# A change to a kernel

A Trainium2 kernel in Tile. Each change is traced through the code before it is run; then its result is given, and at the end why.

## The inputs

From the reference program:

~~~python
kernel_name = 'mk_seq_preln_d1_jaxref_r4_b75da5'
~~~

The reference program's inputs, by name, type and shape:

~~~text
L0_attn_x: float32 [4, 2048, 256]
L0_attn_Wq: float32 [256, 256]
L0_attn_bq: float32 [256]
L0_attn_Wk: float32 [256, 256]
L0_attn_bk: float32 [256]
L0_attn_Wv: float32 [256, 256]
L0_attn_bv: float32 [256]
L0_attn_Wo: float32 [256, 256]
L0_attn_bo: float32 [256]
L0_attn_prior_lambda: float32 []
L0_ffn_wqkv: float32 [2, 256, 1536]
L0_ffn_q_scale: float32 [2, 64]
L0_ffn_k_scale: float32 [2, 64]
L0_ffn_wo: float32 [2, 512, 256]
L0_ffn_ln_g: float32 [2, 256]
L0_ffn_ln_b: float32 [2, 256]
L0_ffn_w1: float32 [2, 256, 1364]
L0_ffn_b1: float32 [2, 1364]
L0_ffn_w2: float32 [2, 682, 256]
L0_ffn_b2: float32 [2, 256]
~~~

## The kernel

This version passes the check below. Parts that the changes do not touch are left out, as marked.

~~~python
from contextlib import ExitStack
from functools import partial
import numpy as np
import concourse.bass as bass
import concourse.tile as tile
from concourse import mybir
from concourse._compat import with_exitstack
F32 = mybir.dt.float32
F32R = mybir.dt.float32r
BF16 = mybir.dt.bfloat16
AF = mybir.ActivationFunctionType
ALU = mybir.AluOpType
AX = mybir.AxisListType
PSUM = bass.MemoryType.PSUM
DRAM = bass.MemoryType.DRAM
P = 128
SHIFT = (0, 112), (112, P - 1)
D = 256
B, N = 4, 2048
NC = N // P
QT = 512
NQT = N // QT
NH, HD = 16, 16
VS = HD + 1
VW = NH * VS + 16
K1 = 3 * HD
HALF = P // 2
# ... lines 28 to 42 stand in the diff
INNER = LH * LD
HID = 682
FULL = HID // P
TAIL = HID - FULL * P
TB = 64
NB = 2 * FULL + 1
EPS = 1e-5
SLOTS, FETCH_AT = 32, -70
AT = {
    "spread": (-20, -11, -8),
    "product": (-1, 5, 22),
# ... lines 54 to 89 left out
    for at in (0, 2 * P):
# ... lines 91 to 102 left out
    half = np.arange(0, LD, 2, dtype=np.float32)
# ... lines 104 to 112 left out
class Timetable:
    def __init__(self):
        self.runs = {}
        self.slot = 0
    def put(self, slot, piece):
        self.runs.setdefault(slot, []).append(piece)
    def add(self, gen, start, stride=1):
        def piece():
            steps = next(gen, self)
            if steps is not self:
                self.put(self.slot + (steps or stride), piece)
        self.put(start, piece)
    def run(self, until=None):
        while self.runs and (until is None or self.slot < until):
            for piece in self.runs.pop(self.slot, []):
# ... lines 128 to 152 left out
):
    nc = tc.nc
    batches = x.shape[0]
    cp = ctx.enter_context(tc.tile_pool(name="const", bufs=1))
    small = ctx.enter_context(tc.tile_pool(name="small", bufs=4))
    dp = ctx.enter_context(tc.tile_pool(name="dram", bufs=1, space=DRAM))
# ... lines 159 to 164 left out
    lw, b1s, b2s, tables = [], [], [], []
    for l in range(DEPTH):
        w = {key: [P, 2, 2 * INNER] for key in "qkv"}
        w["wo"] = [P, 2, 4 * D]
        w["w1"] = [P, 2, 2 * NB * P]
        w["w2"] = [P, 2, (FULL + 1) * D]
        lw.append({key: dp.tile(v, F32, tag=f"{key}{l}", name=f"{key}{l}") for key, v in w.items()})
# ... lines 172 to 178 stand in the diff
            for _ in range(3):
                yield
        def staged(width, name):
            return wp.tile([P, width], F32, tag="s", name=f"s_{name}")
        def store(s, dst, at, name):
            width = s.shape[1]
            h = wp.tile([P, width], F32R, tag="h", name=f"h_{name}", bufs=1)
            low = wp.tile([P, width], F32R, tag="l", name=f"l_{name}", bufs=1)
            nc.gpsimd.tensor_copy(h, s)
            nc.gpsimd.tensor_tensor(low, s, h.bitcast(F32), ALU.subtract)
            yield from landing()
            load(dst[:, 0, at : at + width], h.bitcast(F32))
            load(dst[:, 1, at : at + width], low.bitcast(F32))
        for l in range(DEPTH):
# ... lines 193 to 196 left out
            lb = wp.tile([P, 2, 2], F32, tag="lb", name=f"lb{l}")
            sc = wp.tile([P, 2, LD], F32, tag="sc", name=f"sc{l}")
# ... lines 199 to 214 left out
            for i, key in enumerate("qkv"):
                for k in range(2):
# ... lines 217 to 221 left out
                    yield from landing()
                    yield from store(s, w[key], k * INNER, name)
                    yield
            for i in range(2):
# ... lines 226 to 230 left out
                yield from landing()
                yield from store(s, w["wo"], 2 * i * D, f"wo{l}{i}")
                yield
            half = LD // 2
            for c in range(0, NC, 2):
# ... lines 236 to 239 left out
                yield from landing()
# ... lines 241 to 251 left out
                yield from landing()
                load(tables[l][:, c : c + 2], tb)
                yield
            for k in range(2):
                rows = l_w1[l, k * P : (k + 1) * P, :]
                for at, n in ((0, 3), (3, 2), (FULL, 3), (FULL + 3, 2), (2 * FULL, 1)):
                    name = f"w1{l}{k}{at}"
                    s = staged(n * P, name)
                    if n > 1:
                        i, first = divmod(at, FULL)
                        first = i * HID + first * P
                        load(s, rows[:, first : first + n * P])
# ... lines 264 to 267 left out
                    for _ in range(3):
                        yield from landing()
                    yield from on_pe()
                    ps = psum(f"b1_{name}")
                    for i in range(n):
                        nc.tensor.matmul(
                            ps[:, i : i + 1], s[:, i * P : (i + 1) * P], lb[:, 1, k : k + 1],
                            start=True, stop=True,
# ... lines 276 to 281 stand in the diff
                    yield
            for i in range(0, FULL + 1, 2):
                name = f"w2{l}{i}"
                s = staged(2 * D, name)
                n = min(2, FULL - i)
                load(
                    s[:, : n * D].rearrange("p (k f) -> p k f", f=D),
# ... lines 289 to 294 left out
                yield from landing()
                yield from store(s, w["w2"], i * D, name)
# ... lines 297 to 300 left out
    def norm_stats(parts, name, pinned=False):
        n = len(parts)
        mv = small.tile([P, n, 2], F32, tag=f"mv{n}", name=f"mv_{name}")
        for i, pieces in enumerate(parts):
            st = small.tile([P, len(pieces), 6], F32, tag=f"st{len(pieces)}", name=f"st_{name}_{i}")
            for j, piece in enumerate(pieces):
                stats = nc.vector.bn_stats(st[:, j, :], piece)
                if pinned:
                    tc.keep_in_program_order(stats)
            nc.vector.bn_aggr(mv[:, i, :], st)
        var = small.tile([P, n], F32, tag=f"var{n}", name=f"var_{name}")
        nc.vector.tensor_copy(var, mv[:, :, 1])
        rstd = small.tile([P, n], F32, tag=f"rstd{n}", name=f"rstd_{name}")
        inverse_root(rstd, var, EPS, ALU.add)
        return mv, rstd
# ... lines 316 to 330 stand in the diff
        return rows(t)[4 * g * P : (4 * g + 4) * P, :].rearrange("(c p) d -> p c d", p=P)
    def kept(key):
        return [
            dp.tile([NC, P, D], F32, tag=f"{key}{b}", name=f"{key}{b}") for b in range(batches)
        ]
    x1s, fs = kept("x1"), [kept(f"f{l}") for l in range(DEPTH)]
    def attention():
        with ExitStack() as es:
            lp = es.enter_context(tc.tile_pool(name="lw", bufs=2))
            qp = es.enter_context(tc.tile_pool(name="ap", bufs=2))
            vp = es.enter_context(tc.tile_pool(name="av", bufs=1))
            ep = es.enter_context(tc.tile_pool(name="ae", bufs=8))
            kp = es.enter_context(tc.tile_pool(name="ak", bufs=1))
# ... lines 344 to 354 stand in the diff
                t = xp.tile([P, 4, D], F32, tag="x", name=f"x{b}_{g}")
                queue.dma_start(t, chunks(x[b].rearrange("(c p) d -> c p d", p=P), g))
                return t
            x_first = hp.tile([P, NC, D], F32, tag="oall", name="x_first")
            def load_first(g):
                nc.sync.dma_start(
                    x_first[:, 4 * g : 4 * g + 4], group(x[0].rearrange("(c p) d -> c p d", p=P), g)
                )
            lead_in = es.enter_context(ExitStack())
            lead_in.enter_context(
# ... lines 365 to 378 left out
            def split_w(i):
                s = staged_w.pop(i)
# ... lines 381 to 394 left out
            scratch_v = {b: dp.tile([NC, P, VW], F32, tag=f"sv{b}", name=f"sv{b}") for b in range(1, batches)}
# ... lines 396 to 404 left out
            def other_operands():
                q1.extend(operand(f"q1{i}", QT) for i in range(2, Q_BUFS))
                q2.append(operand("q20", N // 2))
                k2.extend(operand(f"k2{i}", QT, 1.0) for i in range(Q_BUFS))
                k1.append(operand("k11", N // 2))
                kds.append(operand("kd1", QT))
                q2.append(operand("q21", N // 2))
            k2, q2 = [], []
            ins = {}
            def first_stats(g):
# ... lines 415 to 421 left out
                nc.vector.tensor_scalar(var, mv[:, :, 1], EPS, None, ALU.add)
# ... lines 423 to 426 left out
            def first_scaled(g, eng):
                scaled(eng, x_first[:, 4 * g : 4 * g + 4], *ins.pop(g))
            stacks = [
                [
                    [dp.tile([8, K1, N], F32, tag=f"sm{i}{m}{b}", name=f"sm{i}{m}_{b}") for m in range(2)]
                    for i in range(2)
                ]
                for b in range(batches)
            ]
            stacks_d = [
                [dp.tile([8, K1, N // 2], F32, tag=f"sd{m}{b}", name=f"sd{m}_{b}") for m in range(2)]
# ... lines 438 to 448 stand in the diff
            def normed(b, g, xt):
                mv = small.tile([P, 4, 2], F32, tag="mv4", name=f"mv_a{b}_{g}")
                for i in range(4):
                    st = small.tile([P, 1, 6], F32, tag="st1", name=f"st_a{b}_{g}_{i}")
                    nc.vector.bn_stats(st[:, 0, :], xt[:, i])
                    nc.vector.bn_aggr(mv[:, i, :], st)
# ... lines 455 to 457 left out
                nc.vector.tensor_scalar(var, mv[:, :, 1], EPS, None, ALU.add)
# ... lines 459 to 465 left out
                yield from turned(b, g, xt)
            def scaled(eng, xt, neg, rstd):
                for i in range(4):
                    eng.tensor_scalar(
                        xt[:, i], xt[:, i], neg[:, i : i + 1], rstd[:, i : i + 1], ALU.add, ALU.mult
                    )
            def turned(b, g, xt):
# ... lines 473 to 476 left out
                for k in range(2):
                    yield from on_pe()
                    ps = psum(f"xt_{b}_{g}_{k}")
                    for i in range(4):
                        nc.tensor.transpose(
                            ps[:, i * P : (i + 1) * P], xt[:, i, k * P : (k + 1) * P], ident
                        )
                    yield from behind()
# ... lines 485 to 490 stand in the diff
                        stack[:, at * HD : (at + 1) * HD, cols],
                        part[a],
                    )
            def f32r_parts(part, full, name):
                nc.gpsimd.tensor_copy(part[:, 0], full)
                nc.gpsimd.tensor_tensor(part[:, 1], full, part[:, 0].bitcast(F32), ALU.subtract)
            def project_qk(b, i, m, g, given=None):
                name = f"{b}_{i}_{m}_{g}"
                yield from on_pe()
# ... lines 500 to 510 stand in the diff
                    nc.scalar.activation(given[0], ps, AF.Identity, bias=bias)
                    nc.vector.scalar_tensor_tensor(
# ... lines 513 to 521 stand in the diff
                    return
                part = qp.tile([P, 2, QT], F32R, tag="part", name=f"part_{name}", bufs=PART)
                f32r_parts(part, full, name)
                fillers.put(
                    fillers.slot + 4,
                    partial(
                        store, nc.sync, stacks[b][i][m], slice(g * QT, (g + 1) * QT),
# ... lines 529 to 532 left out
            def differences(b, m, i):
                name = f"{b}_{m}_{i}"
                left, right = keys.pop((m, 2 * i)), keys.pop((m, 2 * i + 1))
                part = qp.tile([P, 2, QT], F32R, tag="part", name=f"partd_{name}", bufs=PART)
                nc.gpsimd.tensor_tensor(right, right, left, ALU.subtract)
                f32r_parts(part, right, name)
# ... lines 539 to 544 left out
            def first_tiles():
                def halves(t):
                    return [t[:, a] for a in range(2)]
                for n in range(2):
                    yield halves(qp.tile([P, 2, QT], F32R, tag="part", name=f"first_p{n}", bufs=PART))
# ... lines 550 to 554 left out
                yield [lp.tile([P, QT], F32R, tag="s", name=f"first_s{a}") for a in range(2)]
            def first_differences(i, given):
                left, right = keys.pop((0, 2 * i)), keys.pop((0, 2 * i + 1))
                nc.vector.tensor_tensor(right, right, left, ALU.subtract)
                nc.vector.tensor_copy(given[0], right)
                nc.vector.tensor_tensor(given[1], right, given[0].bitcast(F32), ALU.subtract)
            def hand_over(dst, halves, at, parts, of):
                for half in halves:
                    for n, a in enumerate(of):
                        first = half * HALF + n * HD
                        nc.sync.dma_start(
                            dst[first : first + HD, at : at + QT].bitcast(F32),
                            parts[a][:HD].bitcast(F32),
                        )
            def keep(queue, stack, g, parts, of):
                for at, a in enumerate(of):
                    queue.dma_start(
                        stack[:, at * HD : (at + 1) * HD, g * QT : (g + 1) * QT],
                        parts[a].bitcast(F32),
                    )
            def by_head(t):
                return t[:, : NH * VS].rearrange("p (h d) -> p h d", d=VS)
            def project_v(b, g, pair):
                c = 4 * g + 2 * pair
# ... lines 579 to 591 stand in the diff
                else:
                    ts = [
                        vp.tile([P, VW], F32, tag="v", name=f"v_{b}_{c + i}", bufs=V_BUFS) for i in range(2)
                    ]
                    vs[b, c], vs[b, c + 1] = ts
                for t in ts:
                    nc.gpsimd.memset(by_head(t)[:, :, HD:], 1.0)
                    nc.gpsimd.memset(t[:, NH * VS :], 0.0)
                yield from behind()
                for i in range(2):
                    dst = by_head(ts[i])[:, :, :HD]
                    src = ps[:, i * D : (i + 1) * D].rearrange("p (h d) -> p h d", d=HD)
                    bias = bv_sb.rearrange("p (h d) -> p h d", d=HD)
                    if b:
                        nc.vector.tensor_tensor(dst, src, bias, ALU.add)
# ... lines 607 to 612 stand in the diff
            def load_v(b, c):
                t = vs[b, c] = vp.tile([P, VW], F32, tag="v", name=f"v_{b}_{c}", bufs=V_BUFS)
                nc.sync.dma_start(t, scratch_v[b][c])
            def projections(b, parts):
                ahead = {}
                if "first" in parts:
                    ahead[0] = load_x(b, 0)
                    yield 12
                for g in range(4):
                    if "first" in parts:
                        xt = ahead.pop(g)
                        if g < 3:
                            ahead[g + 1] = load_x(b, g + 1)
                        yield from normed(b, g, xt)
                        for i in range(2):
                            yield from project_qk(b, i, 0, g)
                    if "second" in parts:
                        for i in range(2):
                            yield from project_qk(b, i, 1, g)
                    if "v" in parts:
                        for pair in range(2):
                            yield from project_v(b, g, pair)
                    if g % 2:
                        for m in range(2):
                            if ("first", "second")[m] in parts:
                                yield from differences(b, m, g // 2)
# ... lines 639 to 641 left out
            def load_halves(dst, src, starts, n):
                for half, at in enumerate(starts):
# ... lines 644 to 646 left out
            def load_piece(dst, piece, i, turn):
                h, at = divmod(piece, NQT)
                if h < batches * NH:
                    of, m, r = own_stack(stacks, h)
                    first = (at * QT + turn * P) % N
                    load_halves(dst[piece % Q_BUFS], of[i][m][r], (first, first), QT)
# ... lines 653 to 661 left out
            def in_band(first, at):
                off = at * P - (REACH - 1)
                lo, hi = max(first, off), min(first + QT, off + BAND)
                return lo - first, hi - first, lo - off, hi - off
            tops = {}
            def by_band(qc, kt):
                at = WIDE + kt * QT - qc * P
                first = WIDE - (REACH - 1)
                return wide[:, at : at + QT] if first - QT < at < first + BAND else None
            mores, pairs = {}, {}
            def chunk(u):
                return (u + TURN) % NC
            def apart(u, half):
                return any(by_band(chunk(u), 2 * half + i) is not None for i in range(2))
            def in_pair(u, right):
                return sorted(range(2), key=lambda half: apart(u, half) == bool(right))
            def pair_of_products(u, right):
                h = u // NC
                for ahead in (h, h + 1):
                    if ahead not in tops:
                        tops[ahead] = small.tile([P, NC, 4], F32, tag="tops", name=f"tops_{ahead}")
                        nc.gpsimd.memset(tops[ahead], LOWEST)
                for half in in_pair(u, right):
                    rows = half_rows(half)
                    if right and not apart(u, half):
# ... lines 687 to 693 stand in the diff
                    )
            def tile_max(u, right, half):
                ps = pairs.pop((u, right, half))
                qc, kt = chunk(u), 2 * half + right
                top = tops[u // NC][:, qc, kt : kt + 1]
                prior = by_band(qc, kt)
                if prior is None:
                    nc.vector.tensor_reduce(top, ps, AX.X, ALU.max)
                else:
# ... lines 703 to 717 stand in the diff
                    neg.rearrange("p a c -> p (a c)"), tops.pop(h), AX.X, ALU.max, negate=True
                )
                yield
                part = small.tile([P, 2, 2, NC // 2], F32R, tag="negp", name=f"negp_{h}")
                nc.vector.tensor_copy(part[:, :, 0], neg)
                yield
                nc.vector.tensor_tensor(part[:, :, 1], neg, part[:, :, 0].bitcast(F32), ALU.subtract)
# ... lines 725 to 752 left out
            def score_pair(s, n):
                h, kc = divmod(s, NC)
                for j in tiles_of(s)[n]:
                    rows = half_rows(j // 2)
                    ps = sums[s, j] = psum(f"s2_{s}_{j}")
# ... lines 758 to 761 left out
                    )
            def add_priors(s, n):
                for j in tiles_of(s)[n]:
                    if by_dve(s, j):
                        lo, hi, blo, bhi = prior_of(s, j)
                        ps = sums[s, j]
                        nc.vector.tensor_tensor(ps[:, lo:hi], ps[:, lo:hi], band[:, blo:bhi], ALU.add)
# ... lines 769 to 774 stand in the diff
                if kc == 0:
                    accs[h] = pacc.tile([P, QT], F32, tag="acc", name=f"acc_{h}")
                acc = accs[h]
                for j in range(NQT):
                    nc.tensor.matmul(
                        acc[32 * j : 32 * j + 32, :], vs[b, kc][:, own * VS : own * VS + 32],
                        es_.pop((s, j)), start=kc == 0, stop=kc == NC - 1,
                    )
            def kept_sums(h):
                o = outs[h] = op.tile([P, QT], F32, tag="o", name=f"o_{h}")
                acc, half = accs.pop(h), QT // 2
# ... lines 786 to 795 left out
            def normalize(h):
# ... lines 797 to 799 left out
                o = outs.pop(h).rearrange("p (c d) -> p c d", d=32)
# ... lines 801 to 806 left out
            def residual(b):
                last = b == batches - 1
                queue = nc.sync if last else nc.gpsimd
                x1s_ = {}
                def fetch(g):
                    t = x1s_[g] = load_x(b, g, queue, apart_by_four)
                    add = partial(
                        nc.gpsimd.tensor_tensor,
                        t, t, bo_sb.unsqueeze(1).to_broadcast([P, 4, D]), ALU.add,
                    )
                    if last:
                        tc.keep_in_program_order(add())
                    else:
                        fillers.put(fillers.slot + 6, add)
                if not last:
# ... lines 822 to 824 left out
                for n in range(8):
                    g, k = divmod(n, 2)
                    if k == 0:
                        oTs.append([
# ... lines 829 to 831 left out
                    yield from on_pe()
                    ps = psum(f"oT_{b}_{g}_{k}")
# ... lines 834 to 837 left out
                            ident,
                        )
                    yield from behind()
                    by_chunk = ps.rearrange("p (c j t) -> p c j t", c=4, j=4)
                    high, rest = (
                        oTs[g][a][:, k].rearrange("p (j c t) -> p c j t", c=4, j=4) for a in range(2)
                    )
# ... lines 845 to 850 stand in the diff
                for g in range(4):
                    x1 = x1s_.pop(g)
                    oT = oTs[g]
# ... lines 854 to 871 stand in the diff
                        yield 2
                        st = small.tile([P, 1, 6], F32, tag="st1", name=f"st_f{b}_{g}_{i}")
                        nc.vector.bn_stats(st[:, 0, :], x1[:, i])
                        nc.vector.bn_aggr(mv[:, i, :], st)
                    var = small.tile([P, 4], F32, tag="var4", name=f"var_f{b}_{g}")
                    rstd = small.tile([P, 4], F32, tag="rstd4", name=f"rstd_f{b}_{g}")
                    nc.vector.tensor_scalar(var, mv[:, :, 1], EPS, None, ALU.add)
# ... lines 879 to 882 left out
                    if not last:
                        yield
                    for i in range(4):
                        if last:
                            nc.scalar.activation(f[:, i], x1[:, i], AF.Identity, bias=neg[:, i : i + 1])
                            nc.scalar.activation(f[:, i], f[:, i], AF.Copy, scale=rstd[:, i : i + 1])
                        else:
                            nc.gpsimd.tensor_scalar(
                                f[:, i], x1[:, i], neg[:, i : i + 1], rstd[:, i : i + 1],
                                ALU.add, ALU.mult,
                            )
                    queue.dma_start(apart_by_four(fs[0][b], g), f)
                    if g < 2:
                        if last:
                            fetch(g + 2)
                        else:
                            fillers.put(fillers.slot + 5, partial(fetch, g + 2))
# ... lines 900 to 971 left out
            first = WIDE - (REACH - 1)
            nc.gpsimd.memset(wide[:, :first], 0.0)
            nc.gpsimd.memset(wide[:, first + BAND :], 0.0)
            nc.vector.tensor_copy(wide[:, first : first + BAND], band)
            units = NH * NC
            total = batches * units
            fillers, end, sums_end = Timetable(), iter(()), iter(())
            active = [0]
            def counted(gen):
                active[0] += 1
                yield from gen
                active[0] -= 1
            def when_quiet(gen):
                for steps in gen:
                    yield steps
                    while active[0]:
# ... lines 988 to 1003 stand in the diff
            transfers = es.enter_context(ExitStack())
            transfers.enter_context(tc.manual_schedule(engines={mybir.EngineType.Pool, mybir.EngineType.SP}))
            for t in range(total + LEAD + 4):
                if t == total:
                    transfers.close()
                h, at = divmod(t, NC)
                if at == (LOAD_AT if h else SECOND) and h + 1 < batches * NH:
                    load_keys(h + 1)
                if at == WEIGHTS_AT and 0 < h < batches * NH:
                    load_weights(h)
                if t % 4 == 1:
                    load_piece(q1, t // 4 + AHEAD, 0, TURN)
                if (t - LEAD) % 4 == 1 and t - LEAD > -4 * AHEAD:
                    load_piece(k2, (t - LEAD) // 4 + AHEAD, 1, 0)
                for step in ORDER if t >= LEAD else FIRST:
                    what, u = step.rstrip("'"), t - step.count("'")
# ... lines 1020 to 1039 stand in the diff
                                both_max(u, half)
                        if what == "m" and u % NC == NC - 1:
                            end = negated(u // NC)
                    elif what in "FE":
                        fill(t, int(what == "E"))
                    elif not 0 <= s < total:
                        continue
                    elif what in "AB":
                        score_pair(s, int(what == "B"))
                    elif what[0] == "b":
                        add_priors(s, int(what == "bB"))
                    elif what[0] == "x":
                        weights(s, in_turn(s)[int(what[1])])
                    else:
                        weigh(s)
                s = t - LEAD - 1
                b, at = divmod(s - (NH - 1) * NC, NH * NC)
                if 0 <= at < NC and 0 <= b < batches - 1:
                    load_v(b + 1, at)
            phase["at"] = None
            fillers.run()
    def local_layers():
        with ExitStack() as es:
            def pool(name, bufs, **kwargs):
                return es.enter_context(
                    tc.tile_pool(name=name, bufs=bufs, reuse_waits="tile", **kwargs)
                )
            w1p, tp, fp, wp, w2p = (
                pool("fw1", 1), pool("ft", 2), pool("f", 1), pool("fw", 2), pool("fw2", 1)
            )
            pp, pq = pool("fp", 6, space=PSUM), pool("fpq", 2, space=PSUM)
            def psum(name):
                banks = pq if name.startswith("qkv_") else pp
                return banks.tile([P, 512], F32, tag="ps", name=name)
# ... lines 1074 to 1077 left out
            def load(l, keys):
                for key in keys:
                    src = lw[l][key]
                    p = w1p if key in "qkv" else w2p
                    t = p.tile(list(src.shape), F32R, tag=f"w{key}", name=f"w{key}_{l}")
# ... lines 1083 to 1092 left out
            def each(f, n):
                return [partial(f, i) for i in range(n)]
            def fetch(l, b, g):
# ... lines 1096 to 1100 left out
                first = 4 * g * P - 1
                if g:
                    nc.sync.dma_start(
                        sh, flat[first : first + 4 * P, P:].rearrange("(c p) d -> p c d", p=P)
# ... lines 1105 to 1115 left out
            def project(at, l, b, c):
# ... lines 1117 to 1119 left out
                def start():
# ... lines 1121 to 1124 left out
                    ps = m["hps"] = psum(f"ht_{name}").rearrange("p (k t) -> p k t", t=P)[:, :2]
# ... lines 1126 to 1136 left out
                def product(i):
                    wt = ws[l, "qkv"[i]].rearrange("p a (k f) -> p a k f", k=2)
                    ps = m["ps", i] = psum(f"qkv_{name}_{i}")
                    dense(
                        ps,
                        [[m["ht"][a][:, k] for a in range(2)] for k in range(2)],
                        [[wt[:, a, k] for a in range(2)] for k in range(2)],
                    )
                put(at, "product", each(product, 3))
# ... lines 1146 to 1159 left out
                def square_sum(i):
                    nc.vector.tensor_reduce(
                        m["ss"][:, i * LH : (i + 1) * LH], m["sq", i], AX.X, ALU.add
                    )
                def rotate(i):
                    r4 = s["r"][:, i].rearrange("p h (s d) -> p h s d", s=2)
                    t4 = m["t", i].rearrange("p h (s d) -> p h s d", s=2)
                    for half, op in ((0, ALU.subtract), (1, ALU.add)):
# ... lines 1168 to 1187 left out
            def attend(at, l, b, c):
# ... lines 1189 to 1193 left out
                def turn(i):
                    flat = s["r"][:, i].rearrange("p h d -> p (h d)")
                    ps = psum(f"{'qk'[i]}t_{name}")
# ... lines 1197 to 1220 left out
                def product(pair):
                    ps = m["ps", pair] = psum(f"sim_{name}_{pair}").rearrange(
                        "p (a t) -> p a t", a=2
                    )
                    for par in range(2):
                        for part in range(2):
                            nc.tensor.matmul(
                                ps[:, par, :width], q[:, par, pair, :],
                                kst[:, par, part, windows, pair, :], start=part == 0, stop=part == 1,
                            )
                def masked(pair):
                    if pair == 0:
                        s["p"] = wp.tile([P, LH, 2 * P], F32, tag="sim", name=f"sim_{name}")
                        for key in ("top", "sums", "inv"):
                            m[key] = small.tile([P, LH], F32, tag=f"l{key}", name=f"{key}_{name}")
                    for par in range(2):
                        h = 2 * pair + par
                        nc.vector.tensor_tensor_reduce(
                            s["p"][:, h, :width], m["ps", pair][:, par, :width], masks, 1.0,
                            3.0 * MASKED, ALU.add, ALU.max, m["top"][:, h : h + 1],
# ... lines 1241 to 1263 left out
                put(at, "sim", each(product, 4))
# ... lines 1265 to 1267 left out
            def gather(at, l, b, c):
# ... lines 1269 to 1272 left out
                def turn(pair):
                    ps = m["ps", pair] = psum(f"pT_{name}_{pair}").rearrange(
# ... lines 1275 to 1283 left out
                def copied(pair):
                    pT = m["pT", pair] = wp.tile(
# ... lines 1286 to 1289 left out
                def weigh(half):
                    if half == 0:
                        m["po"] = psum(f"po_{name}").rearrange("p (a t) -> p a t", a=4)
# ... lines 1293 to 1307 left out
                def high_o():
                    m["oT"] = [
                        wp.tile([P, 4, P], F32R, tag=f"oT{i}", name=f"oT{i}_{name}", bufs=1)
# ... lines 1311 to 1313 left out
                def out_product():
                    wt = ws[l, "wo"].rearrange("p a (k f) -> p a k f", k=4)
                    m["lo"] = psum(f"lo_{name}")[:, :D]
                    dense(
# ... lines 1318 to 1321 left out
                def add():
                    own = fgs[l, b, c // 4][:, c % 4, :]
                    nc.vector.tensor_tensor(own, own, m["lo"], ALU.add)
                    state.pop((l, b, c - 1), None)
                put(at, "out", [high_o, lambda: low(m["oT"][1], m["po"], m["oT"][0]), out_product, add])
            def glu(at, l, b, g):
                name = f"{l}_{b}_{g}"
                m = {}
                def shift():
                    f = m["f"] = fgs[l, b, g]
                    sh = m["sh"] = wp.tile([P, 4, P], F32, tag="shg", name=f"shg_{name}", bufs=1)
                    if g:
                        before = fgs.pop((l, b, g - 1))
# ... lines 1335 to 1345 left out
                def normed(i):
                    if i == 0:
                        m["hn"] = [
                            wp.tile([P, 4, P], F32, tag="gate", name=f"hn{k}_{name}", bufs=FULL + 1)
                            for k in range(2)
                        ]
                    for k, src in enumerate((m["f"][:, i, :P], m["sh"][:, i, :])):
# ... lines 1353 to 1357 left out
                def turn(k):
                    if k == 0:
                        m["ht"] = [
                            wp.tile([P, 2, QT], F32R, tag=f"gt{i}", name=f"gt{i}_{name}", bufs=1)
                            for i in range(2)
                        ]
                    ps = m["t", k] = psum(f"hnt_{name}_{k}")
# ... lines 1365 to 1374 left out
                order = list(range(FULL, NB)) + list(range(FULL))
                def expand(n):
                    w1 = ws[l, "w1"].rearrange("p a (k c f) -> p a k c f", k=2, f=P)
                    ps = m["ps", n] = psum(f"w1_{name}_{order[n]}")
                    dense(
# ... lines 1380 to 1384 left out
                def gate(i):
                    t = wp.tile([P, QT], F32, tag="gate", name=f"gate_{name}_{i}", bufs=FULL + 1)
# ... lines 1387 to 1389 left out
                    gates.append(t)
                def gelu():
                    tail = wp.tile([P, QT], F32, tag="res", name=f"gatel_{name}")
# ... lines 1393 to 1395 left out
                    gates.append(tail)
# ... lines 1397 to 1399 left out
                def middle(i):
                    t = gates[i]
                    if i < FULL:
                        nc.vector.scalar_tensor_tensor(
                            t, m["ps", FULL + 1 + i], b1[:, i : i + 1], t, ALU.add, ALU.mult
# ... lines 1405 to 1407 left out
                def high_m(i):
                    mid = m["mid", i] = [
                        wp.tile([P, QT], F32R, tag=f"mid{a}", name=f"mid{a}_{name}_{i}")
# ... lines 1411 to 1422 left out
                def contract(i):
                    w2 = ws[l, "w2"].rearrange("p a (k f) -> p a k f", k=FULL + 1)
                    mid = m["mid", i]
                    if i == 0:
                        m["sum"] = [
                            psum(f"w2{n}_{name}").rearrange("p (a d) -> p a d", a=2)
                            for n in range(2)
                        ]
                    for t in range(4):
                        tok = slice(t * P, (t + 1) * P)
                        ps = m["sum"][t // 2][:, t % 2, :]
                        if i < FULL:
                            dense(
                                ps, [[a[:, tok] for a in mid]], [[w2[:, a, i] for a in range(2)]],
                                first=i == 0 and t % 2 == 0, last=False,
# ... lines 1438 to 1448 left out
                def before(i):
                    c = slice(2 * i, 2 * i + 2)
                    res = m["res", i] = wp.tile([P, 2, D], F32, tag="res", name=f"res_{name}_{i}")
                    nc.gpsimd.tensor_tensor(
                        res, m["f"][:, c, :], b2s[l].unsqueeze(1).to_broadcast([P, 2, D]), ALU.add
                    )
                    if l == DEPTH - 1:
                        x1 = wp.tile([P, 2, D], F32, tag="shg", name=f"x1_{name}_{i}", bufs=1)
                        nc.sync.dma_start(x1, group(x1s[b], g)[:, c, :])
                        nc.gpsimd.tensor_tensor(res, res, x1, ALU.add)
                def after(i):
                    c, res = slice(2 * i, 2 * i + 2), m["res", i]
                    nc.vector.tensor_tensor(res, res, m["sum"][i], ALU.add)
# ... lines 1462 to 1469 left out
            steps = [(l, b, c) for l in range(DEPTH) for b in range(batches) for c in range(NC)]
            for step, (l, b, c) in enumerate(steps):
                at = SLOTS * (step + 1)
                if b == 0 and c == 0:
                    if l:
                        tt.put(at + AT["spread"][0], partial(load, l, ("q", "k", "v")))
                    tt.put(at + AT["turn"][0], partial(load, l, ("wo",)))
                    tt.put(at + AT["stats"][0] - 20, partial(load, l, ("w1", "w2")))
                if c % 4 == 0:
                    tt.put(max(0, at + FETCH_AT), partial(fetch, l, b, c // 4))
# ... lines 1480 to 1487 left out
def arrange(inputs):
# ... lines 1489 to 1495 left out
    arrays = {
# ... lines 1497 to 1500 left out
        "wqkvo": np.stack([attn(f"W{n}").T for n in "qkvo"]),
# ... lines 1502 to 1516 left out
def kernel(**inputs):
    import concourse.bacc as _bacc
    from concourse.bass_utils import run_bass_kernel_spmd as _run
    arrays = arrange(inputs)
    nc = _bacc.Bacc("TRN2", target_bir_lowering=False, num_devices=1)
    args = [
        nc.dram_tensor(f"in_{k}", v.shape, mybir.dt.from_np(v.dtype), kind="ExternalInput").ap()
        for k, v in arrays.items()
    ]
    args.append(nc.dram_tensor("out_0", (B, N, D), F32, kind="ExternalOutput").ap())
    with tile.TileContext(nc) as tc:
        encoder_kernel(tc, *args)
    r = _run(nc, [{f"in_{k}": v for k, v in arrays.items()}], core_ids=[0])
    return r.results[0]["out_0"]
~~~

## The check

Each version is built for the chip and then run in the instruction-level simulator with its race detector on. The run must end, and the outputs must be finite and agree with the reference within bounds. A version can fail by a data race, a semaphore race, a deadlock, NaN or inf, wrong values, a read of memory that it has not written, or a refusal by the build. The simulator fills memory that was never written with NaN and refuses most reads of bytes that still belong to an earlier tile. Tile gives a tile its slot at its first write; tiles of one tag take their slots in the order in which the code first writes them, while other ready work may be reordered; a deadlock over slots is found when the kernel is built.

## Change 1, to the kernel above

~~~diff
--- before.py
+++ after.py
@@ -28,15 +28,17 @@
 Q1, K2 = (0, 0, 1), (0, 1, 0)
 LEAD = 22
 LOAD_AT, WEIGHTS_AT, AHEAD = 2, 7, 5
-ORDER = "m' R A F r dR bA x0 B E L bB x2 W' dL x1 x3".split()
-FIRST = "m' R r dR bA L bB F dL E x3".split()
-BETWEEN = "bA", "bB", "dL", "x3"
+ORDER = "x3' R A F m' dR1 x2' r x0 B bA L E x1 W' dR2 bB dL1 dL2".split()
+FIRST = "m' R r dR1 dR2 bA L bB F dL1 dL2 E".split()
+BETWEEN = "bA", "dR2", "bB", "dL2"
+SUMS = "R", "dR1"
+THIRDS, BANKS = 3, 7
 PROJECT_AT, STRIDE, XT_BUFS = 60, 1, 4
 REACH = 60
 BAND = P + 2 * (REACH - 1)
 WIDE = QT
 SECOND, TURN = 12, 8
-PART, FULLS, MORE, P1 = 2, 4, 2, 3
+PART, FULLS, MORE = 2, 4, 2
 Q_BUFS, V_BUFS = 6, NC + 2
 LOWEST = -3.0e38
 DEPTH, LH, LD = 2, 8, 64
@@ -172,7 +174,7 @@
         b1s.append(cp.tile([P, NB], F32, tag=f"b1{l}", name=f"b1{l}"))
         b2s.append(cp.tile([P, D], F32, tag=f"b2{l}", name=f"b2{l}"))
         tables.append(dp.tile([P, NC, 4, LD], F32, tag=f"td{l}", name=f"td{l}"))
-    def prepare_layers(wp, psum, on_pe, behind):
+    def prepare_layers(wp, psum, release, on_pe, behind):
         def load(dst, src):
             nc.sync.dma_start(dst, src)
         def landing():
@@ -276,6 +278,7 @@
                         )
                     yield from behind()
                     nc.vector.tensor_tensor(b1[:, at : at + n], b1[:, at : at + n], ps[:, :n], ALU.add)
+                    release(f"b1_{name}")
                     nc.gpsimd.tensor_scalar(s, s, lb[:, 0, k : k + 1], None, ALU.mult)
                     yield
                     yield from store(s, w["w1"], (k * NB + at) * P, name)
@@ -316,15 +319,20 @@
     def evacuate(h, l, ps):
         nc.scalar.copy(h, ps)
         nc.vector.tensor_tensor(l, ps, h.bitcast(F32), ALU.subtract)
-    def dense(ps, lefts, rights, last=True, first=True):
+    def dense_products(ps, lefts, rights, last=True, first=True):
         n = len(lefts)
+        products = []
         for k in range(n):
             (lh, ll), (rh, rl) = lefts[k], rights[k]
             for i, (a, c) in enumerate(((lh, rh), (lh, rl), (ll, rh))):
-                nc.tensor.matmul(
-                    ps, a, c, start=first and k == 0 and i == 0,
+                products.append(partial(
+                    nc.tensor.matmul, ps, a, c, start=first and k == 0 and i == 0,
                     stop=last and k == n - 1 and i == 2,
-                )
+                ))
+        return products
+    def dense(*args, **kwargs):
+        for product in dense_products(*args, **kwargs):
+            product()
     def rows(t):
         return t.rearrange("c p d -> (c p) d")
     def group(t, g):
@@ -344,11 +352,14 @@
             op = es.enter_context(tc.tile_pool(name="ao", bufs=2))
             hp = es.enter_context(tc.tile_pool(name="ah", bufs=1))
             xp = es.enter_context(tc.tile_pool(name="ax", bufs=2))
-            p1 = es.enter_context(tc.tile_pool(name="p1", bufs=P1, space=PSUM))
-            p2 = es.enter_context(tc.tile_pool(name="p2", bufs=7 - P1, space=PSUM))
+            pp = es.enter_context(tc.tile_pool(name="pp", bufs=1, space=PSUM))
             pacc = es.enter_context(tc.tile_pool(name="pa", bufs=1, space=PSUM))
+            free, taken = list(range(BANKS)), {}
             def psum(name):
-                return p2.tile([P, 512], F32, tag="ps", name=name)
+                i = taken[name] = free.pop(0)
+                return pp.tile([P, 512], F32, tag=f"ps{i}", name=name)
+            def release(name):
+                free.append(taken.pop(name))
             def apart_by_four(t, g):
                 return t.rearrange("(j g) p d -> g p j d", g=4)[g]
             def load_x(b, g, queue=nc.gpsimd, chunks=group):
@@ -438,11 +449,21 @@
                 for b in range(batches)
             ]
             xts, keys = {}, {}
-            phase = {"at": None, "taken": False}
-            def on_pe():
-                while phase["at"] is not None and (phase["at"] or phase["taken"]):
+            phase = {"at": None, "taken": False, "open": False}
+            def on_pe(more=False):
+                while phase["at"] is not None and (
+                    phase["at"] or phase["taken"] or (phase["open"] and not more)
+                ):
                     yield 1
                 phase["taken"] = True
+            def in_thirds(products):
+                n = len(products) // THIRDS
+                phase["open"] = True
+                for i, product in enumerate(products):
+                    if i and i % n == 0 and phase["at"] is not None and not phase["early"]:
+                        yield from on_pe(more=True)
+                    product()
+                phase["open"] = False
             def behind():
                 while phase["at"] == 0:
                     yield 1
@@ -485,6 +506,7 @@
                     nc.scalar.copy(t[0][:, k], ps)
                     yield 1
                     nc.vector.tensor_tensor(t[1][:, k], ps, t[0][:, k].bitcast(F32), ALU.subtract)
+                    release(f"xt_{b}_{g}_{k}")
             def store(queue, stack, cols, part, parts):
                 for at, a in enumerate(parts):
                     queue.dma_start(
@@ -500,11 +522,11 @@
                 ps = psum(f"pqk_{name}")
                 xT = xts[b, g]
                 feats = slice(m * P, (m + 1) * P)
-                dense(
+                yield from in_thirds(dense_products(
                     ps,
                     [[w[:, a, i, k, feats] for a in range(2)] for k in range(2)],
                     [[xT[a][:, k] for a in range(2)] for k in range(2)],
-                )
+                ))
                 yield from behind()
                 bias = bqk_sb[:, i, m : m + 1]
                 if given:
@@ -513,9 +535,11 @@
                         given[1], ps, bias, given[0].bitcast(F32), ALU.add, ALU.subtract
                     )
                     if not i:
+                        release(f"pqk_{name}")
                         return
                 full = qp.tile([P, QT], F32, tag="full", name=f"full_{name}", bufs=FULLS)
                 nc.scalar.activation(full, ps, AF.Identity, bias=bias)
+                release(f"pqk_{name}")
                 if i:
                     keys[m, g] = full
                 if given:
@@ -579,13 +603,15 @@
                 xT = xts[b, g]
                 yield from on_pe()
                 ps = psum(f"pv_{b}_{c}")
+                products = []
                 for i in range(2):
                     tok = slice((2 * pair + i) * P, (2 * pair + i + 1) * P)
-                    dense(
+                    products += dense_products(
                         ps[:, i * D : (i + 1) * D],
                         [[xT[a][:, k, tok] for a in range(2)] for k in range(2)],
                         [[w[:, a, 2, k, :] for a in range(2)] for k in range(2)],
                     )
+                yield from in_thirds(products)
                 if b:
                     both = vp.tile([P, 2, VW], F32, tag="vst", name=f"vst_{b}_{c}", bufs=2)
                     ts = [both[:, i] for i in range(2)]
@@ -607,6 +633,7 @@
                     else:
                         nc.scalar.copy(dst, src)
                         nc.gpsimd.tensor_tensor(dst, dst, bias, ALU.add)
+                release(f"pv_{b}_{c}")
                 if b:
                     nc.sync.dma_start(scratch_v[b][c : c + 2].rearrange("c p d -> p c d"), both)
                 yield
@@ -687,7 +714,7 @@
                         keys = kds[h % 2][rows, :]
                     else:
                         keys = k1[h % 2][rows, right * QT : (right + 1) * QT]
-                    ps = pairs[u, right, half] = p1.tile([P, QT], F32, tag="s1", name=f"s1_{u}_{right}{half}")
+                    ps = pairs[u, right, half] = psum(f"s1_{u}_{right}{half}")
                     nc.tensor.matmul(
                         ps, q1[u // 4 % Q_BUFS][rows, u % 4 * P : (u % 4 + 1) * P], keys,
                         start=True, stop=True,
@@ -703,15 +730,18 @@
                     nc.vector.tensor_tensor_reduce(
                         ps, ps, prior, 1.0, LOWEST, ALU.add, ALU.max, top
                     )
+                release(f"s1_{u}_{right}{half}")
             def positive(u, half):
                 more = mores[u, half] = ep.tile([P, QT], F32, tag="more", name=f"more_{u}_{half}", bufs=MORE)
                 nc.scalar.activation(more, pairs.pop((u, 1, half)), AF.Relu)
+                release(f"s1_{u}_1{half}")
             def both_max(u, half):
                 ps, more = pairs.pop((u, 0, half)), mores.pop((u, half))
                 nc.vector.tensor_tensor_reduce(
                     more, ps, more, 1.0, LOWEST, ALU.add, ALU.max,
                     tops[u // NC][:, chunk(u), 2 * half : 2 * half + 1],
                 )
+                release(f"s1_{u}_0{half}")
             def negated(h):
                 neg = small.tile([P, 2, NC // 2], F32, tag="neg", name=f"neg_{h}")
                 nc.vector.tensor_reduce(
@@ -769,6 +799,7 @@
             def weights(s, j):
                 e = es_[s, j] = ep.tile([P, QT], F32, tag="e", name=f"e_{s}_{j}")
                 nc.scalar.activation(e, sums.pop((s, j)), AF.Exp)
+                release(f"s2_{s}_{j}")
             def weigh(s):
                 h, kc = divmod(s, NC)
                 b, own = divmod(h, NH)
@@ -845,6 +876,7 @@
                     nc.scalar.copy(high, by_chunk)
                     yield 1
                     nc.vector.tensor_tensor(rest, by_chunk, high.bitcast(F32), ALU.subtract)
+                    release(f"oT_{b}_{g}_{k}")
                 if last:
                     fetch(0)
                     fetch(1)
@@ -854,18 +886,21 @@
                     for i in (0, 2):
                         yield from on_pe()
                         ps = psum(f"ao_{b}_{g}_{i}")
+                        products = []
                         for n in range(2):
                             tok = slice((i + n) * P, (i + n + 1) * P)
-                            dense(
+                            products += dense_products(
                                 ps[:, n * D : (n + 1) * D],
                                 [[oT[a][:, k, tok] for a in range(2)] for k in range(2)],
                                 [[w[:, a, 3, k, :] for a in range(2)] for k in range(2)],
                             )
+                        yield from in_thirds(products)
                         yield from behind()
                         nc.vector.tensor_tensor(
                             x1[:, i : i + 2], x1[:, i : i + 2],
                             ps.rearrange("p (c f) -> p c f", c=2), ALU.add,
                         )
+                        release(f"ao_{b}_{g}_{i}")
                     queue.dma_start(apart_by_four(x1s[b], g), x1)
                     mv = small.tile([P, 4, 2], F32, tag="mv4", name=f"mv_f{b}_{g}")
                     for i in range(4):
@@ -988,16 +1023,16 @@
                         yield 1
             fillers.add(projections(0, ("v",)), 0)
             fillers.add(projections(0, ("second",)), 2 * SECOND)
-            fillers.add(when_quiet(prepare_layers(lp, psum, on_pe, behind)), 2 * (LEAD + 4), 2)
+            fillers.add(when_quiet(prepare_layers(lp, psum, release, on_pe, behind)), 2 * (LEAD + 4), 2)
+            def between(b):
+                yield from residual(b)
+                if b + 2 < batches:
+                    yield from counted(projections(b + 2, ("first", "second", "v")))
+            fillers.add(counted(projections(1, ("first", "second", "v"))), 2 * PROJECT_AT, STRIDE)
             for b in range(batches):
-                if b:
-                    fillers.add(
-                        counted(projections(b, ("first", "second", "v"))),
-                        2 * ((b - 1) * units + PROJECT_AT), STRIDE,
-                    )
-                fillers.add(counted(residual(b)), 2 * ((b + 1) * units + LEAD + 3))
+                fillers.add(between(b), 2 * ((b + 1) * units + LEAD + 3))
             def fill(t, at):
-                phase["at"], phase["taken"] = at, False
+                phase["at"], phase["taken"], phase["early"] = at, False, t < LEAD
                 fillers.run(2 * t + at + 1)
             lead_in.close()
             es.enter_context(tc.manual_schedule(engines={mybir.EngineType.PE, mybir.EngineType.Activation, mybir.EngineType.DVE}))
@@ -1020,20 +1055,20 @@
                     s = u - LEAD
                     if what in BETWEEN:
                         next(end, None)
-                    if what in ("R", "dR"):
+                    if what in SUMS:
                         done, at = divmod(t - LEAD - 1, NC)
                         if what == "R" and at == 0 and 0 < done <= batches * NH:
                             sums_end = kept_sums(done - 1)
                         next(sums_end, None)
-                    if what in "RLrm" or what in ("dR", "dL"):
+                    if what in "RLrm" or what[0] == "d":
                         if not 0 <= u < total:
                             continue
                         if what in "RL":
                             pair_of_products(u, int(what == "R"))
                         for half in range(2):
                             if apart(u, half):
-                                if what[0] == "d":
-                                    tile_max(u, int(what == "dR"), half)
+                                if what[0] == "d" and int(what[2]) == 1 + (half and apart(u, 0)):
+                                    tile_max(u, int(what[1] == "R"), half)
                             elif what == "r":
                                 positive(u, half)
                             elif what == "m":
~~~

### Trace

1. The diff, hunk by hunk.
 - Constants: `ORDER`, `FIRST`, `BETWEEN` are rewritten; `SUMS`, `THIRDS`, `BANKS = 7` are new; `P1` goes.
 - `prepare_layers` takes `release` and calls it after the `b1_` add.
 - `dense` is split into a list builder, `dense_products`, and a runner.
 - Pools `p1` (3) and `p2` (4) become `pp`, `bufs=1`, tags `ps0` to `ps6`, with the Python list `free` and the dict `taken`.
 - `phase` gains `open`; `on_pe(more)` and `in_thirds` are new.
 - `release` is added for `xt_`, `pqk_`, `pv_`, `s1_`, `s2_`, `oT_`, `ao_`.
 - qk, v and output products go through `in_thirds`.
 - `residual` is no longer `counted`; projections of batch b+2 follow residual b in `between`.
 - The loop's tests on step names change.

2. PSUM space. `pp` has 7 tags of [128, 512] F32, one bank each, and `pacc` has one. The total is 8 banks, and the Trainium skill's page on PSUM gives 8 banks of 2 KiB per partition. It fits.

3. Can a bank pass on while it is still read? `release` only edits `free`; the next `pp.tile(..., tag=f"ps{i}")` is another tile of a one-slot tag, so its first write waits for the former tile's accessors. Each release follows the last reader: `activation(more, ...)`, the tensor_tensor_reduce, `AF.Exp`, the second half of `evacuate` style pairs. Readers are emitted before the later writer, and PE, Activation and DVE keep code order under `manual_schedule`. No wait can point forward, so neither a race nor a slot cycle arises here.

4. Names. `s1_{u}_{right}{half}` is made with `int(what == "R")` and released by `tile_max` with `int(what[1] == "R")`; `positive` and `both_max` write 1 and 0. `s2_{s}_{j}` matches. In `project_qk`, with `given` and i=0 the release precedes `return`; with i=1 it falls to the one after `full`. One release each.

5. The `d` steps. The test is `int(what[2]) == 1 + (half and apart(u, 0))`. Half 0 gives 1. Half 1 gives 2 if half 0 is apart, otherwise 1. Every apart half is therefore reduced exactly once by `dR1/dR2` and once by `dL1/dL2`, in both orders of steps.

6. Does `free.pop(0)` find the list empty in the steady loop? `by_band` needs 512·kt − 128·qc in (−571, 187). For qc=0 only kt=0 and 1 could matter, and only kt=0 fits; qc=7 and 8 make both halves apart; every qc has at least one apart half. So at most one left tile waits for `m'`.
 - Start of t: x2, x3 of s−1 hold 2 and the left tile 1.
 - `x3'` leaves 2; `R` gives 4; `A` gives 6; `F` with one filler gives 7.
 - `m'` 6, `dR1` 5 and `x2'` 4; then `r` gives 3, `x0` 2, `B` 4, `L` 6.
 - Both halves apart, with a carried left tile: 7 after `F`, then 6, 5, 4, no change at `r`, `x0` 3, `B` 5, `L` 7.
 The peak is 7, equal to `BANKS`, given one filler bank.

7. Can two filler banks be held? `on_pe` admits one start per `F`, and `open` bars others through the thirds. `pv`, `pqk`, `ao` and `b1` are released at `E`. `xt_` and `oT_` are held over `yield 1` into the next `F`; the same generator then releases before its own next take. Another generator standing earlier in that slot would take an eighth bank. `xt_` steps in `projections` are counted, so `prepare_layers` is paused by `when_quiet`. Residual is not counted now, so `b1_` and `oT_` may meet. This would be an IndexError at build if prepare enters its `on_pe` during the eight `oT` steps near t=281 or the later residual starts. Prepare takes a bank only once per roughly fifteen steps, and its position depends on yields in lines 193 to 251, parts of which are left out. The suspicion stays open as a possibility.

8. `in_thirds`. For qk there are 6 products, n=2, with pauses before i=2 and 4. For v and output there are 12, n=4, with pauses before 4 and 8. The second group's `start=True` comes at i=6, after the first group's 6 products, so by the Trainium skill's zero-region rule it clears bits of a finished sum only. Between thirds other matmuls write other banks. `phase["early"]` is read only when `phase["at"]` is not None, and `fill` sets both. After the loop `at` is None, so a paused generator continues.

9. New step order. `x0` now stands before `bA`, and `x1` before `bB`. Would an exp read a tile whose prior is not yet added? That holds only if `in_turn(s)[0]` is `by_dve`. Both definitions lie in lines 725 to 752, left out and unchanged. The printed lines do not show a wrong pairing. `x2'` and `x3'` follow `bB` of the former step, and `W'` follows both, so `weigh(s-1)` finds four `es_`.

10. Sums and maxima. `SUMS` gives two nexts, at `R` and `dR1`, both before `W'`, as `R` and `dR` did; the accumulator of the last head is therefore read before `kc == 0` writes again. `BETWEEN` gives four nexts after `m'`, and `dL2` of the last u is in the former step, so `tops.pop(h)` follows every maximum.

11. Timing of batch 2. Its projections start after residual 0 (t=281 plus about 62) and need roughly 100 to 115 steps, so they end near 460. Loads for head 32 begin near 492 to 498. The DRAM writes are emitted before the reads, by about 30 steps.

12. Forecast. Nothing certain fails on the printed lines. The riskiest change is the manual bank list at exactly 7; it is held by `phase["taken"]` with `phase["open"]`, except for the possible meeting of `oT_` and `b1_`. Next come the unseen `in_turn` order and the batch 2 margin. A pass is somewhat more likely than a refusal by the build.

Verdict before the run: it passes the check (chance of passing: 60 in 100).

### Result

The version passed the check. It also gave the right result on a Trainium2 chip.

## Why change 1 passed

A near version deadlocked:

~~~text
DeadlockException: Deadlock detected!
Tile x2_0_13144 (needed by I-13145, InstDMACopy from kernel.py::367) is waiting for a slot of tag 'x' of pool 'ax' (bufs=2); all of that tag's slots are held by x0_2_12548, x0_3_12992.
Tile s2_300_1_13425 (needed by I-13426, InstMatmult from kernel.py::788) is waiting for a slot of tag 'ps5' of pool 'pp' (bufs=1); all of that tag's slots are held by s1_321_00_13383.
If the tiles on a line above must be live at the same time, raise bufs= for their tag or give some of them another tag.
  line 1562, in kernel: with tile.TileContext(nc) as tc:
~~~

From that version to this one:

~~~diff
--- before.py
+++ after.py
@@ -1025,11 +1025,11 @@
             fillers.add(projections(0, ("second",)), 2 * SECOND)
             fillers.add(when_quiet(prepare_layers(lp, psum, release, on_pe, behind)), 2 * (LEAD + 4), 2)
+            def between(b):
+                yield from residual(b)
+                if b + 2 < batches:
+                    yield from counted(projections(b + 2, ("first", "second", "v")))
+            fillers.add(counted(projections(1, ("first", "second", "v"))), 2 * PROJECT_AT, STRIDE)
             for b in range(batches):
-                if b:
-                    fillers.add(
-                        counted(projections(b, ("first", "second", "v"))),
-                        2 * ((b - 1) * units + PROJECT_AT), STRIDE,
-                    )
-                fillers.add(residual(b), 2 * ((b + 1) * units + LEAD + 3))
+                fillers.add(between(b), 2 * ((b + 1) * units + LEAD + 3))
             def fill(t, at):
                 phase["at"], phase["taken"], phase["early"] = at, False, t < LEAD
~~~

The easiest place to break is the tag `x` of pool `ax`, which has `bufs=2`. `load_x` takes a slot from it for both `residual` (through `fetch`) and `projections`.

In the near version the projections of batch 2 were added at slot 2 * (256 + 60), that is t = 316, while `residual(0)` starts at t = 281. `in_thirds` makes each of its eight `ao_` products wait for two further `F` turns, so it was still running. The message shows this: `x2_0` waits while `x0_2` and `x0_3` hold both slots.

Pool is under `manual_schedule`. The Pool load of `x2_0` therefore likely stood ahead of the Pool work that must finish with `x0_2`: `nc.gpsimd.tensor_scalar`. The `ps5` line is likely downstream: twelve slots after its load, at t = 322, the `bn_stats` of `x2_0` in `normed` stands on DVE ahead of the `both_max` that reads `s1_321_00`.

`between` prevents it: `yield from residual(b)` must end before `projections(b + 2, ...)` emits its first `load_x`. Of the projections that call `load_x`, only `projections(1, ...)` keeps a fixed start, at t = 60.

The kernel before the change had the same two starts. Its `ao_` products ran undivided, so its residual was likely far enough on by t = 316; this was not run separately. The deciding rule, two slots and in-order Pool issue, comes from the code and the message.

The trace in hindsight. The outcome was reached without the main risk: step 11 treats the new order of `between` only as a question of when batch 2's loads come, and no step counts the two `x` slots shared by `fetch` and `projections`. Step 12 therefore names the bank list as riskiest, while the near version broke first on tag `x`. Steps 6 and 7 decided the forecast, and their peak of 7 recounts correctly. The clean build settles step 7's doubt: no `free.pop(0)` met an empty list. The pass also settles step 9's doubt about `x0` before `bA` and step 11's margin in this run. Steps 7 and 9 rested on left-out lines; the lengths in step 11 ("about 62", "100 to 115 steps") and step 7's "roughly fifteen steps" were estimates.

To carry over. When a change stretches one of two interleaved generators over more steps, recount the slots of every tag they share, SBUF tags as well as PSUM banks. On an engine kept in program order, check that no load waiting for a slot is issued ahead of the work that frees it.
